# A change to a kernel

A Trainium2 kernel in raw Bass. Each change is traced through the code before it is run; then its result is given, and at the end why.

## The inputs

The reference program's inputs, by name, type and shape:

~~~text
x: float32 [4, 256, 128]
ctx_768: float32 [4, 256, 96]
mask_BxS2_bk0: bool [4, 256]
g_xattn: float32 [1]
g_ffn: float32 [1]
L0_xattn_ln_x_g: float32 [96]
L0_xattn_ln_x_b: float32 [96]
L0_xattn_ln_l_g: float32 [128]
L0_xattn_ln_l_b: float32 [128]
L0_xattn_qn_g: float32 [64]
L0_xattn_kn_g: float32 [64]
L0_xattn_Wq: float32 [128, 128]
L0_xattn_Wkv: float32 [256, 96]
L0_xattn_Wlkv: float32 [256, 128]
L0_xattn_Wo: float32 [128, 128]
L0_xattn_bo: float32 [128]
L0_ffn_expert_sel: float32 [32, 128]
L0_ffn_keys: float32 [32, 128, 64]
L0_ffn_values: float32 [32, 64, 128]
~~~

## The kernel

This version passes the check below. Parts that the changes do not touch are left out, as marked.

~~~python
from contextlib import ExitStack
import numpy as np
import concourse.bass as bass
from concourse import mybir
P = 128
ALU = mybir.AluOpType
ACT = mybir.ActivationFunctionType
F32 = mybir.dt.float32
F32R = mybir.dt.float32r
BF16 = mybir.dt.bfloat16
U8 = mybir.dt.uint8
B, S, D, DC = 4, 256, 128, 96
HEADS, DH = 2, 64
E, F = 32, 64
TOP = 4
SH = 97
EC = E * F // P
QUARTER = EC * P // 4
WARM_UP = 1
RING = 4
WHOLE = 8
NT = B * S // P
BT = S // P
KT = 2 * BT
HALF = 2
HB = B // HALF
HT = NT // HALF
HN = HT * P
SLOTS = 6
NR = KT * HEADS + BT * HEADS
LN_EPS = 1e-5
RMS_EPS = 1e-8
BIG = 2.0 ** 100
SATURATED = 16.6355323
SENTINEL = -3.0e38
TAKEN = -1.0e38
WOA = D + 1
PE_ORDER = """
    warm 0, warm 1, warm 2, warm 3, warm 4, warm 5, warm 6, warm 7, warm 8, warm 9, warm 10, warm 11, warm 12,
# ... lines 40 to 42 left out
    turn_qk 2, row_max 1.0, row_max 1.1, vlat 3, vctx 3, project 3, row_max 2.0, row_max 2.1, turn_max 1,
    attend 0.0, attend 0.1, weights 1.0, turn_max 2, turn_qk 3, weights 1.1, weights 2.0, attend 1.0, attend 1.1,
    row_max 3.0, row_max 3.1, turn_max 3, turn_mid 0, weights 2.1, weights 3.0, turn_mid 1, select 0, attend 2.0,
    attend 2.1, select 1, weights 3.1, turn_gates 0, turn_gates 1, attend 3.0, attend 3.1, up 0.0, turn_mid 2,
    up 0.1, up 0.2, up 0.3, down 0.0, up 0.4, down 0.1, up 0.5, select 2, down 0.2, up 0.6, down 0.3, up 0.7,
    down 0.4, up 0.8, down 0.5, turn_mid 3, up 0.9, down 0.6, up 0.10, down 0.7, up 0.11, turn_gates 2, select 3,
    down 0.8, up 0.12, down 0.9, up 0.13, down 0.10, up 0.14, down 0.11, turn_gates 3, up 0.15, down 0.12,
    up 1.0, down 0.13, down 0.14, up 1.1, down 0.15, up 1.2, up 1.3, down 1.0, turn_res 0, turn_res 1,
    turn_res 2, turn_res 3, up 1.4, down 1.1, up 1.5, up 1.6, down 1.2, up 1.7, down 1.3, up 1.8, down 1.4,
    up 1.9, down 1.5, up 1.10, down 1.6, up 1.11, up 1.12, down 1.7, up 1.13, down 1.8, up 1.14, down 1.9,
    up 1.15, down 1.10, down 1.11, down 1.12, down 1.13, down 1.14, down 1.15
"""
DVE_ORDER = """
    stats_in 0, norm_in 0, scale_wo 0, stats_in 1, norm_in 1, stats_in 2, sum_qk 0, norm_in 2, norm_qk 0,
    sum_qk 1, row_max 0.0, row_max 0.1, norm_qk 1, stats_in 3, turn_max 0, norm_in 3, sum_qk 2, norm_qk 2,
    row_max 1.0, row_max 1.1, row_max 2.0, row_max 2.1, turn_max 1, sum_qk 3, norm_qk 3, turn_max 2, out_proj 0,
    stats_mid 0, norm_mid 0, row_max 3.0, row_max 3.1, out_proj 1, stats_mid 1, turn_max 3, turn_mid 0,
    norm_mid 1, turn_mid 1, select 0, select 1, out_proj 2, stats_mid 2, norm_mid 2, up 0.0, out_proj 3, up 0.1,
    turn_mid 2, up 0.2, up 0.3, stats_mid 3, up 0.4, up 0.5, select 2, up 0.6, up 0.7, norm_mid 3, up 0.8,
    up 0.9, split 0.8, turn_mid 3, up 0.10, split 0.9, up 0.11, select 3, split 0.10, up 0.12, split 0.11,
    up 0.13, split 0.12, up 0.14, split 0.13, up 0.15, split 0.14, split 0.15, up 1.0, up 1.1, split 1.0, up 1.2,
    split 1.1, up 1.3, split 1.2, up 1.4, split 1.3, up 1.5, split 1.4, up 1.6, split 1.5, up 1.7, split 1.6,
    up 1.8, split 1.7, up 1.9, finish 0, split 1.8, up 1.10, split 1.9, up 1.11, split 1.10, up 1.12, split 1.11,
    up 1.13, split 1.12, up 1.14, split 1.13, up 1.15, split 1.14, split 1.15, finish 1
"""
ACT_ORDER = """
    stats_in 0, constants 0, norm_in 0, turn_in 0, fold 0, stats_in 1, project 0, stats_in 2, norm_in 1,
    turn_in 1, sum_qk 0, project 1, vlat 0, vctx 0, vlat 1, vctx 1, turn_qk 0, round_qk 0, norm_in 2, turn_in 2,
    split_keys 0, sum_qk 1, split_keys 1, vlat 2, vctx 2, project 2, stats_in 3, split_keys 2, weights 0.0,
    turn_qk 1, round_qk 1, sum_qk 2, norm_in 3, turn_in 3, split_keys 3, weights 0.1, turn_qk 2, round_qk 2,
    vlat 3, vctx 3, project 3, sum_qk 3, weights 1.0, turn_qk 3, round_qk 3, stats_mid 0, weights 1.1,
    weights 2.0, stats_mid 1, turn_mid 0, weights 2.1, weights 3.0, turn_mid 1, select 0, select 1, weights 3.1,
    turn_gates 0, turn_gates 1, stats_mid 2, turn_mid 2, split_values 0, split_values 1, split_values 2,
    split_values 3, stats_mid 3, select 2, split 0.8, turn_mid 3, split 0.9, split 0.10, turn_gates 2, select 3,
    split 0.11, split 0.12, split 0.13, turn_gates 3, split 0.14, split 0.15, split 1.0, split 1.1, turn_res 0,
    turn_res 1, turn_res 2, turn_res 3, split 1.2, split 1.3, split 1.4, split 1.5, split 1.6, split 1.7,
    split 1.8, split 1.9, split 1.10, split 1.11, split 1.12, split 1.13, split 1.14, split 1.15
"""
A_LAT, A_CTX = 0, 4 * DH
A_SEL = A_CTX + HEADS * DH
A_COLS = A_SEL + E
V_LG, V_LB, V_CG, V_CB, V_QG, V_KG, V_GX, V_GF = range(8)
VECS = 8
B_LV, B_CV = 0, HEADS * D
B_WO = B_CV + HEADS * DC
B_COLS = B_WO + HEADS * D
def stages(order):
    for entry in order.split(","):
        stage, at = entry.split()
        at = tuple(int(i) for i in at.split("."))
        yield stage, at if len(at) > 1 else at[0]
def gated_block(nc, x_in, ctx_in, wa_in, wb_in, mask_in, keys_in, values_in, out):
    with ExitStack() as ctx:
        def sb(name, shape, dt=F32):
            return ctx.enter_context(nc.sbuf_tensor(name, shape, dt))
        def sem(name):
            return ctx.enter_context(nc.semaphore(name))
# ... lines 100 to 102 left out
        wa = sb("wa", [P, A_COLS])
        wb = sb("wb", [DH + 1, B_COLS])
        folded = sb("folded", [P, 2 * HEADS * D])
        bo = sb("bo", [P, D])
# ... lines 107 to 119 left out
        bn_in = sb("bn_in", [P, B, KT, 6])
        mv_in = sb("mv_in", [P, B, KT, 2])
        var_in = sb("var_in", [P, B, KT])
        ln_in = sb("ln_in", [P, B, KT])
        rs_in = sb("rs_in", [P, B, 4, KT])
        nb_in = sb("nb_in", [P, B, BT])
        xn = sb("xn", [P, NT, D])
        cn = cx
        inT = sb("inT", [P, SLOTS // 2, B, S])
        xnT, cnT = inT[:, 0, :, :], inT[0:DC, 1, :, :]
        vw = sb("vw", [P, B, KT, HEADS, WOA])
        sq = sb("sq", [P, B, NR, DH])
        ss = sb("ss", [P, B, NR])
        ms = sb("ms", [P, B, NR])
        ln_qk = sb("ln_qk", [P, B, NR])
        rs_qk = sb("rs_qk", [P, B, 4, NR])
        qk = sq
        kT, kT_hi = sb("kT", [P, B, KT * P]), sb("kT_hi", [P, B, KT * P], F32R)
        qT, qT_hi = sb("qT", [P, B, S]), sb("qT_hi", [P, B, S], F32R)
        gq = sb("gq", [P, 1])
        junk = sb("junk", [P, 2, KT * P], BF16)
        mx = sb("mx", [P, B, BT, HEADS])
        shift_c = sb("shift_c", [P, B, BT, SH], BF16)
        prob = sb("prob", [P, 2, HEADS, KT, S])
        rsum = sb("rsum", [P, NT, HEADS])
        x_mid0 = sb("x_mid0", [P, NT, D])
        x_mid = sb("x_mid", [P, NT, D])
        bn_mid = sb("bn_mid", [P, B, BT, 6])
        mv_mid = sb("mv_mid", [P, B, BT, 2])
        ln_mid = sb("ln_mid", [P, B, BT])
        rs_mid = sb("rs_mid", [P, B, 4, BT])
        xm = xn
        xm_hi, xm_lo = sb("xm_hi", [P, B, S], F32R), sb("xm_lo", [P, B, S], F32R)
        logit = sb("logit", [P, NT, E + 8])
        top = sb("top", [P, NT, 8])
        want = sb("want", [P, NT, 8])
        left = sb("left", [P, NT, E + 8])
        exp_l = keys[:, 3 * HN:3 * HN + NT * E].rearrange("p (t e) -> p t e", t=NT)
        one_e = keys[:, 3 * HN + NT * E:4 * HN].rearrange("p (t e) -> p t e", t=NT)
        sig = sb("sig", [P, NT, E])
        gate = sb("gate", [P, NT, E])
        gateT = sb("gateT", [E, B, S])
        gate_rows = nc.dram_tensor("gate_rows", (E, B * S), F32, kind="Internal").ap()
        gated = inT[:, :, :, :].rearrange("p i b s -> p (i b s)").rearrange("p (i n) -> p i n", i=SLOTS)
        hid = keys[:, 0:3 * HN].rearrange("p (i n) -> p i n", i=3)
        hid_hi, hid_lo = sb("hid_hi", [P, RING, HN], F32R), sb("hid_lo", [P, RING, HN], F32R)
        x_midT = xn[:, :, :].rearrange("p (b t) d -> p b (t d)", b=B)
        res = x_mid0[:, :, :].rearrange("p (b t) d -> p b (t d)", b=B)
        bank = [ctx.enter_context(nc.psum_tensor(f"bank{i}", [P, 512], F32)) for i in range(8)]
        H_BANK, ACC_BANK = (0, 1, 2), (3, 7)
        TURN_IN, PROJECT, TURN_QK, ROW_MAX, TURN_MAX, OUT, TURN_MID, SELECT, TURN_GATES = 0, 1, 4, 7, 10, 17, 19, 20, 21
        def bank_of(b, use):
            return bank[2 * b + use % 2]
        def value_bank(b, kind):
            return bank[6 + kind] if b < HB else bank_of(b, 1 - kind)
        def head_bank(b, a):
            return bank[2 * b + a]
        LOADS = (slice(0, BT), slice(BT, 2 * BT), slice(2 * BT, NT))
        in_x = [sem(f"in_x{i}") for i in range(len(LOADS))]
        in_cx = [sem(f"in_cx{i}") for i in range(len(LOADS))]
        in_wa, in_wb, in_bo, in_mask = sem("in_wa"), sem("in_wb"), sem("in_bo"), sem("in_mask")
        in_keys, in_values = sem("in_keys"), sem("in_values")
        out_done = sem("out_done")
        ident_zero, ident_ready, ident_b_ready = sem("ident_zero"), sem("ident_ready"), sem("ident_b_ready")
        ones_ready, zeros_ready, shift_ready = sem("ones_ready"), sem("zeros_ready"), sem("shift_ready")
        sentinels_ready = sem("sentinels_ready")
        keys_lo_ready, values_lo_ready = sem("keys_lo_ready"), sem("values_lo_ready")
        eps_ready, bo_ready, bias_ready = sem("eps_ready"), sem("bo_ready"), sem("bias_ready")
        mask_ready, open_ready, shift_mask_ready, wo_ready = sem("mask_ready"), sem("open_ready"), sem("shift_mask_ready"), sem("wo_ready")
        shift_ones_ready = sem("shift_ones_ready")
        dve_step = sem("dve_step")
        gq_ready, sel_ready = sem("gq_ready"), sem("sel_ready")
        var_ready, nb_ready, xn_ready = sem("var_ready"), sem("nb_ready"), sem("xn_ready")
        ms_ready, qk_ready = sem("ms_ready"), sem("qk_ready")
        max_taken, mx_ready, shift_set = sem("max_taken"), sem("mx_ready"), sem("shift_set")
        mid_ready, var_mid_ready, xm_ready, xm_lo_ready = sem("mid_ready"), sem("var_mid_ready"), sem("xm_ready"), sem("xm_lo_ready")
        logit_ready, gates_ready = sem("logit_ready"), sem("gates_ready")
        hid_ready, hid_lo_ready = sem("hid_ready"), sem("hid_lo_ready")
        res_ready = sem("res_ready")
        keys_hi_ready, values_hi_ready = sem("keys_hi_ready"), sem("values_hi_ready")
        squares_ready, hid_hi_ready = sem("squares_ready"), sem("hid_hi_ready")
        tanh_ready, act_step = sem("tanh_ready"), sem("act_step")
        y0_in, y0_qk, y0_mid = sem("y0_in"), sem("y0_qk"), sem("y0_mid")
        cn_ready = sem("cn_ready")
        inT_ready, qkT_ready, qk_hi_ready = sem("inT_ready"), sem("qkT_ready"), sem("qk_hi_ready")
        fold_ready, vlat_ready, vctx_ready = sem("fold_ready"), sem("vlat_ready"), sem("vctx_ready")
        prob_ready = sem("prob_ready")
        xm_hi_ready, exp_ready, gateT_ready = sem("xm_hi_ready"), sem("exp_ready"), sem("gateT_ready")
# ... lines 208 to 216 left out
        def res_bank(b):
            return bank[4 + b % 3]
        def vec(v):
            return vecs_x[:, v:v + 1]
        block = ctx.enter_context(nc.Block())
        @block.sync
        def _(sp):
            for i, t in enumerate(LOADS):
                cols = slice(VECS + D * t.start if i else 0, VECS + D * t.stop)
                sp.dma_start(vecs_x[:, cols], x_in[:, cols]).then_inc(in_x[i], 16)
                sp.dma_start(cx[:, t, :], ctx_in[:, t, :]).then_inc(in_cx[i], 16)
                if i == 0:
                    sp.dma_start(wa[:, :], wa_in).then_inc(in_wa, 16)
                if i == 1:
                    sp.dma_start(wb[:, :], wb_in).then_inc(in_wb, 16)
                    sp.dma_start(mask_u8[:, :, :].rearrange("p b s -> p (b s)"),
                                 mask_in.to_broadcast([P, B * S])).then_inc(in_mask, 16)
                    sp.dma_start(bo[:, :], wb_in[DH:DH + 1, B_WO:B_WO + D].to_broadcast([P, D])).then_inc(in_bo, 16)
            sp.dma_start(keys[:, :], keys_in).then_inc(in_keys, 16)
            sp.dma_start(values[:, :], values_in).then_inc(in_values, 16)
            sp.wait_ge(shift_ones_ready, 1)
            sp.wait_ge(mask_ready, 1)
            sp.wait_ge(open_ready, 1)
            for row in range(32, SH, DH):
                sp.dma_start(shift_l[row:row + 1, :, :], mask_b[row:row + 1, :, :]).then_inc(shift_mask_ready, 16)
            for h in range(HALF):
# ... lines 243 to 253 left out
                        sp.wait_ge(hid_ready, n - SLOTS + 1)
                    sp.dma_start(gated[:, n % SLOTS, :],
                                 gate_rows[2 * c:2 * c + 2, HN * h:HN * (h + 1)].unsqueeze(0).to_broadcast([F, 2, HN])).then_inc(gated_in[n % SLOTS], 16)
            for b in range(B):
                sp.wait_ge(res_ready, b + 1)
                sp.dma_start(out[:, S * b:S * b + S], res[:, b, :]).then_inc(out_done, 16)
            sp.wait_ge(out_done, 16 * B)
        @block.gpsimd
        def _(pool):
            pool.memset(ident[:, :], 0.0).then_inc(ident_zero, 1)
            pool.wait_ge(ident_zero, 1)
            pool.affine_select(out=ident[:, :], in_=ident[:, :], compare_op=ALU.not_equal, fill=1.0, base=0,
                               pattern=[[-1, P]], channel_multiplier=1).then_inc(ident_ready, 1)
            pool.memset(shift_c[:, :, :, :], 0.0).then_inc(zeros_ready, 1)
            pool.wait_ge(zeros_ready, 1)
            pool.memset(shift_c[:, :, :, 32:SH:64], 1.0).then_inc(shift_ready, 1)
            for b in range(B):
                pool.memset(vw[:, b, :, :, D:D + 1], 1.0).then_inc(ones_ready, 1)
            pool.memset(eps[:, :], LN_EPS).then_inc(eps_ready, 1)
            pool.memset(logit[:, :, E:], SENTINEL).then_inc(sentinels_ready, 1)
            pool.memset(want[:, :, TOP:], SENTINEL).then_inc(sentinels_ready, 1)
            pool.wait_ge(in_mask, 16)
            pool.tensor_scalar(mask_b[:, :, 0:S], mask_u8[:, :, :], BIG, -BIG, ALU.mult, ALU.add).then_inc(mask_ready, 1)
            def low_parts(b, src, hi, lo, hi_ready, lo_ready):
                pool.wait_ge(max_done, BT * HEADS * b + 1)
                for q in range(2 * (b % HB), 2 * (b % HB) + 2):
                    part = slice(QUARTER * q, QUARTER * (q + 1))
                    pool.wait_ge(hi_ready, q + 1)
                    pool.tensor_tensor(lo[:, part], src[:, part], hi[:, part].bitcast(F32), ALU.subtract).then_inc(lo_ready, 1)
            def add_bias(h):
                if h == 0:
                    pool.wait_ge(bo_ready, 1)
                    pool.wait_ge(in_x[1], 16)
                else:
                    pool.wait_ge(in_x[2], 16)
                t = slice(HT * h, HT * h + HT)
                pool.tensor_tensor(x_mid0[:, t, :], x[:, t, :], bo[:, :].unsqueeze(1).to_broadcast([P, HT, D]),
                                   ALU.add).then_inc(bias_ready, 1)
            for b in range(HB):
# ... lines 293 to 297 left out
        def _(dve):
            steps = [0]
            def then(ins):
                steps[0] += 1
                ins.then_inc(dve_step, 1)
                dve.wait_ge(dve_step, steps[0])
            def newton(y, v, w):
                then(dve.scalar_tensor_tensor(w[:, 1, :], y, -0.5, y, ALU.mult, ALU.mult))
                then(dve.tensor_tensor(w[:, 2, :], w[:, 1, :], v, ALU.mult))
                then(dve.scalar_tensor_tensor(w[:, 3, :], w[:, 2, :], 1.5, y, ALU.add, ALU.mult))
            def shift_ones():
                dve.memset(shift_l[:, :, :], 1.0).then_inc(shift_ones_ready, 1)
            def scale_wo():
                dve.wait_ge(in_wb, 16)
                dve.wait_ge(tanh_ready, 1)
                wo = wb[:, B_WO:B_WO + HEADS * D]
                dve.tensor_scalar(wo, wo, tanh_g[0:DH + 1, 0:1], None, ALU.mult).then_inc(wo_ready, 1)
            def stats_in(b):
                dve.wait_ge(in_x[min(b, 2)], 16)
# ... lines 317 to 328 left out
            def norm_in(b):
# ... lines 330 to 338 left out
                if b == 0:
                    dve.tensor_scalar(gq[:, :], vec(V_QG), float(DH) ** -0.5, None, ALU.mult).then_inc(gq_ready, 1)
                    dve.wait_ge(gq_ready, 1)
            def sum_qk(b):
                dve.wait_ge(squares_ready, 2 * (b + 1))
                then(dve.tensor_reduce(ss[:, b, :], sq[:, b, :, :], mybir.AxisListType.X, ALU.add))
                dve.tensor_scalar(ms[:, b, :], ss[:, b, :], 1.0 / DH, RMS_EPS * RMS_EPS, ALU.mult, ALU.max).then_inc(ms_ready, 1)
            def norm_qk(b):
                dve.wait_ge(ms_ready, b + 1)
                dve.wait_ge(y0_qk, b + 1)
                newton(rs_qk[:, b, 0, :], ms[:, b, :], rs_qk[:, b, :, :])
                for lo, hi, src in ((0, KT * HEADS, bank_of(b, PROJECT)[:, :]), (KT * HEADS, NR, bank_of(b, PROJECT + 1)[:, 0:S])):
                    dve.tensor_tensor(qk[:, b, lo:hi, :], src.rearrange("p (r d) -> p r d", d=DH),
                                      rs_qk[:, b, 3, lo:hi].unsqueeze(2).to_broadcast([P, hi - lo, DH]),
                                      ALU.mult).then_inc(qk_ready, 1)
            def row_max(b, t):
                if b == 0 and t == 0:
                    dve.wait_ge(mask_ready, 1)
                    dve.wait_ge(open_ready, 1)
                for i in range(HEADS * t, HEADS * t + HEADS):
                    n = BT * HEADS * b + i
                    dve.wait_ge(max_done, n + 1)
                    if n >= 2:
                        dve.wait_ge(max_taken, n - 1)
                    dve.tensor_tensor_reduce(junk[:, n % 2, :], bank_of(b, ROW_MAX + i)[:, :], mask_b[:, b, :], 1.0, SENTINEL,
                                             ALU.add, ALU.max, mx[:, b, i // HEADS, i % HEADS:i % HEADS + 1]).then_inc(max_taken, 1)
                if t < BT - 1:
                    return
                dve.wait_ge(max_taken, BT * HEADS * (b + 1))
                if b == 0:
                    dve.wait_ge(shift_ready, 1)
                dve.tensor_scalar(shift_c[:, b, :, 0:SH:DH], mx[:, b, :, :], -1.0, None, ALU.mult).then_inc(mx_ready, 1)
            def turn_max(b):
                dve.wait_ge(mxT_done, b + 1)
                dve.tensor_copy(shift_r[:, b, :], bank_of(b, TURN_MAX)[0:SH, :].bitcast(BF16)[:, 0:S]).then_inc(shift_set, 1)
            def out_proj(b):
                for t in range(BT):
# ... lines 376 to 386 left out
                for t in range(BT):
                    j = BT * b + t
                    dve.scalar_tensor_tensor(x_mid[:, j, :], bank_of(b, OUT + t)[:, WOA:WOA + D], rsum[:, j, 1:2],
                                             x_mid0[:, j, :], ALU.mult, ALU.add).then_inc(mid_ready, 1)
            def stats_mid(b):
                dve.wait_ge(mid_ready, BT * (b + 1))
                for t in range(BT):
                    last = dve.bn_stats(bn_mid[:, b, t, :], x_mid[:, BT * b + t, :])
                then(last)
                for t in range(BT):
                    dve.bn_aggr(mv_mid[:, b, t, :], bn_mid[:, b, t, :]).then_inc(var_mid_ready, 1)
            def norm_mid(b):
                dve.wait_ge(var_mid_ready, BT * (b + 1))
                dve.wait_ge(y0_mid, b + 1)
# ... lines 401 to 408 left out
                if b == 0:
# ... lines 410 to 412 left out
                    dve.tensor_tensor(sel_lo[:, :], wa[:, A_SEL:A_SEL + E], sel_hi[:, :].bitcast(F32),
                                      ALU.subtract).then_inc(sel_ready, 1)
            def turn_mid(b):
                dve.wait_ge(xm_hi_ready, b + 1)
                dve.tensor_tensor(xm_lo[:, b, :], bank_of(b, TURN_MID)[:, 0:S], xm_hi[:, b, :].bitcast(F32),
                                  ALU.subtract).then_inc(xm_lo_ready, 1)
            def select(b):
                t = slice(BT * b, BT * b + BT)
                tiles = range(BT * b, BT * b + BT)
# ... lines 422 to 436 left out
                dve.scalar_tensor_tensor(gate[:, t, :], left[:, t, 0:E], TAKEN, sig[:, t, :],
                                         ALU.is_lt, ALU.mult).then_inc(gates_ready, 1)
            def up(h, c):
                n = EC * h + c
                dve.wait_ge(up_done, n + 1)
                dve.wait_ge(gated_in[n % SLOTS], 16 * (n // SLOTS + 1))
                free_hid(n - 3)
                dve.scalar_tensor_tensor(hid[:, n % 3, :], bank[H_BANK[n % len(H_BANK)]][:, :], 0.0, gated[:, n % SLOTS, :],
                                         ALU.max, ALU.mult).then_inc(hid_ready, 1)
            def free_hid(n):
                if 0 <= n < WHOLE:
                    dve.wait_ge(down_done, n + 1)
                elif n >= WHOLE:
                    dve.wait_ge(hid_hi_ready, n - WHOLE + 1)
                    dve.wait_ge(hid_lo_ready, n - WHOLE + 1)
            def split(h, c):
                n = EC * h + c
                m = n - WHOLE
                dve.wait_ge(hid_ready, n + 1)
                dve.wait_ge(hid_hi_ready, m + 1)
                if m >= RING:
                    dve.wait_ge(down_done, n - RING + 1)
                dve.tensor_tensor(hid_lo[:, m % RING, :], hid[:, n % 3, :], hid_hi[:, m % RING, :].bitcast(F32),
                                  ALU.subtract).then_inc(hid_lo_ready, 1)
            def finish(h):
                for b in range(HB * h, HB * h + HB):
                    dve.wait_ge(midT_ready, b + 1)
                    dve.wait_ge(down_done, EC * (h + 1))
                    dve.scalar_tensor_tensor(res[:, b, :], bank[ACC_BANK[h]][:, S * (b % HB):S * (b % HB) + S],
                                             tanh_g[:, 1:2], x_midT[:, b, :], ALU.mult, ALU.add).then_inc(res_ready, 1)
            run = {"stats_in": stats_in, "norm_in": norm_in, "sum_qk": sum_qk, "norm_qk": norm_qk,
                   "stats_mid": stats_mid, "row_max": lambda at: row_max(*at), "turn_max": turn_max, "split": lambda at: split(*at),
                   "out_proj": out_proj, "norm_mid": norm_mid, "turn_mid": turn_mid, "select": select,
                   "scale_wo": lambda at: scale_wo(), "up": lambda at: up(*at), "finish": finish}
            shift_ones()
            for stage, at in stages(DVE_ORDER):
                run[stage](at)
        @block.scalar
        def _(act):
            steps = [0]
            def start_rsqrt(y0, ln, v, ready, bias=0.0):
                steps[0] += 1
                act.activation(ln, v, ACT.Ln, bias=bias).then_inc(act_step, 1)
                act.wait_ge(act_step, steps[0])
                act.activation(y0, ln, ACT.Exp, scale=-0.5).then_inc(ready, 1)
            def stats_in(b):
                if b == 0:
                    act.wait_ge(in_x[0], 16)
                    act.activation(tanh_g[:, :], vecs_x[:, V_GX:V_GF + 1], ACT.Tanh).then_inc(tanh_ready, 1)
                    act.preload_act_table_set("natural_log_exp_and_others")
                act.wait_ge(var_ready, b + 1)
                start_rsqrt(rs_in[:, b, 0, :], ln_in[:, b, :], var_in[:, b, :], y0_in)
            def norm_in(b):
                act.wait_ge(nb_ready, b + 1)
                for t in range(BT):
                    j = BT * b + t
                    act.activation(cn[:, j, :], cx[:, j, :], ACT.Identity, bias=nb_in[:, b, t:t + 1],
                                   scale=rs_in[:, b, 3, BT + t:BT + t + 1]).then_inc(cn_ready, 1)
            def constants(i):
                act.wait_ge(ident_ready, 1)
                act.activation(ident_b[:, :], ident[:, :], ACT.Copy).then_inc(ident_b_ready, 1)
                act.activation(mask_b[:, :, S:], ident[:, 0:1].unsqueeze(2).to_broadcast([P, B, S]), ACT.Copy,
                               scale=0.0).then_inc(open_ready, 1)
                act.wait_ge(in_bo, 16)
                act.activation(bo[:, :], bo[:, :], ACT.Copy, scale=tanh_g[:, 0:1]).then_inc(bo_ready, 1)
            def turn_in(b):
                bk = bank_of(b, TURN_IN)
                act.wait_ge(inT_done, b + 1)
                act.activation(xnT[:, b, :], bk[:, 0:S], ACT.Identity, bias=vec(V_LB), scale=vec(V_LG)).then_inc(inT_ready, 1)
                act.activation(cnT[0:DC, b, :], bk[0:DC, S:2 * S], ACT.Identity, bias=vec(V_CB)[0:DC], scale=vec(V_CG)[0:DC]).then_inc(inT_ready, 1)
            def project(b):
                act.wait_ge(proj_done, 2 * b + 1)
                act.activation(sq[:, b, 0:KT * HEADS, :].rearrange("p r d -> p (r d)"), bank_of(b, PROJECT)[:, :],
                               ACT.Square).then_inc(squares_ready, 1)
                act.wait_ge(proj_done, 2 * b + 2)
                act.activation(sq[:, b, KT * HEADS:NR, :].rearrange("p r d -> p (r d)"), bank_of(b, PROJECT + 1)[:, 0:S],
                               ACT.Square).then_inc(squares_ready, 1)
            def fold(i):
                act.wait_ge(fold_done, 1)
                act.activation(folded[:, 0:HEADS * D], bank[7][:, 0:HEADS * D], ACT.Copy).then_inc(fold_ready, 1)
                act.activation(folded[0:DC, HEADS * D:], bank[7][0:DC, HEADS * D:], ACT.Copy).then_inc(fold_ready, 1)
            def vlat(b):
                act.wait_ge(vlat_done, b + 1)
                act.activation(vw[:, b, BT:, :, 0:D], value_bank(b, 0)[:, :].rearrange("p (t a d) -> p t a d", t=BT, a=HEADS),
                               ACT.Copy).then_inc(vlat_ready, 1)
            def vctx(b):
                act.wait_ge(vctx_done, b + 1)
                act.activation(vw[:, b, 0:BT, :, 0:D], value_bank(b, 1)[:, :].rearrange("p (t a d) -> p t a d", t=BT, a=HEADS),
                               ACT.Copy).then_inc(vctx_ready, 1)
            def split_keys(q):
                if q == 0:
                    act.wait_ge(in_keys, 16)
                act.activation(k_hi[:, QUARTER * q:QUARTER * (q + 1)], keys[:, QUARTER * q:QUARTER * (q + 1)],
                               ACT.Copy).then_inc(keys_hi_ready, 1)
            def split_values(q):
                if q == 0:
                    act.wait_ge(in_values, 16)
                act.activation(v_hi[:, QUARTER * q:QUARTER * (q + 1)], values[:, QUARTER * q:QUARTER * (q + 1)],
                               ACT.Copy).then_inc(values_hi_ready, 1)
            def sum_qk(b):
                act.wait_ge(ms_ready, b + 1)
                start_rsqrt(rs_qk[:, b, 0, :], ln_qk[:, b, :], ms[:, b, :], y0_qk)
            def turn_qk(b):
                if b == 0:
                    act.wait_ge(gq_ready, 1)
                act.wait_ge(qkT_done, 2 * b + 1)
                act.activation(qT[:, b, :], bank_of(b, TURN_QK + 1)[:, 0:S], ACT.Copy, scale=gq[:, :]).then_inc(qkT_ready, 1)
                act.wait_ge(qkT_done, 2 * b + 2)
                act.activation(kT[:, b, :], bank_of(b, TURN_QK)[:, :], ACT.Copy, scale=vec(V_KG)).then_inc(qkT_ready, 1)
            def round_qk(b):
                act.wait_ge(qkT_ready, 2 * b + 1)
                act.activation(qT_hi[:, b, :], qT[:, b, :], ACT.Copy).then_inc(qk_hi_ready, 1)
                act.wait_ge(qkT_ready, 2 * b + 2)
                act.activation(kT_hi[:, b, :], kT[:, b, :], ACT.Copy).then_inc(qk_hi_ready, 1)
            def weights(b, i):
                for a in range(HEADS):
                    act.wait_ge(score_done, HEADS * (2 * b + i) + a + 1)
                    if b >= 2 and i == 0 and a == 0:
                        act.wait_ge(attend_done, BT * (b - 1))
                    act.activation(prob[:, b % 2, a, 2 * i:2 * i + 2, :],
                                   head_bank(b, a)[:, :].rearrange("p (t s) -> p t s", t=2),
                                   ACT.Exp).then_inc(prob_ready, 1)
            def stats_mid(b):
                if b == 0:
                    act.wait_ge(eps_ready, 1)
                act.wait_ge(var_mid_ready, BT * (b + 1))
                start_rsqrt(rs_mid[:, b, 0, :], ln_mid[:, b, :], mv_mid[:, b, :, 1], y0_mid, eps[:, 0:1])
            def turn_mid(b):
                act.wait_ge(xmT_done, b + 1)
                act.activation(xm_hi[:, b, :], bank_of(b, TURN_MID)[:, 0:S], ACT.Copy).then_inc(xm_hi_ready, 1)
            def select(b):
                t = slice(BT * b, BT * b + BT)
                if b == 0:
                    act.wait_ge(keys_lo_ready, EC * P // QUARTER)
                act.wait_ge(logit_ready, b + 1)
                act.activation(exp_l[:, t, :], logit[:, t, 0:E], ACT.Exp, scale=-1.0).then_inc(exp_ready, 1)
            def turn_gates(b):
                act.wait_ge(gateT_done, b + 1)
                act.activation(gateT[:, b, :], bank_of(b, TURN_GATES)[0:E, 0:S], ACT.Copy).then_inc(gateT_ready, 1)
            def split(h, c):
                n = EC * h + c
                m = n - WHOLE
                act.wait_ge(hid_ready, n + 1)
                if m >= RING:
                    act.wait_ge(down_done, n - RING + 1)
                act.activation(hid_hi[:, m % RING, :], hid[:, n % 3, :], ACT.Copy).then_inc(hid_hi_ready, 1)
            def turn_res(b):
                act.wait_ge(midT_done, b + 1)
                act.wait_ge(xmT_done, b + 1)
                act.activation(x_midT[:, b, :], res_bank(b)[:, 0:S], ACT.Copy).then_inc(midT_ready, 1)
            run = {"constants": constants, "stats_in": stats_in, "norm_in": norm_in, "turn_in": turn_in, "project": project, "sum_qk": sum_qk, "turn_qk": turn_qk, "round_qk": round_qk,
                   "split_keys": split_keys, "split_values": split_values, "split": lambda at: split(*at),
                   "weights": lambda at: weights(*at), "fold": fold, "vlat": vlat, "vctx": vctx, "stats_mid": stats_mid,
                   "turn_mid": turn_mid, "select": select, "turn_gates": turn_gates,
                   "turn_res": turn_res}
            for stage, at in stages(ACT_ORDER):
                run[stage](at)
        @block.tensor
        def _(pe):
            def half(t, h):
                return t[:, HB * h:HB * h + HB, :].rearrange("p b s -> p (b s)")
            def product(o, lhs, rhs, start, stop):
                (lh, ll), (rh, rl) = lhs, rhs
                pe.matmul(o, ll, rh, start=start, stop=False)
                pe.matmul(o, lh, rl, start=False, stop=False)
                return pe.matmul(o, lh, rh, start=False, stop=stop)
            def warm(i):
                if i == 0:
                    pe.wait_ge(ident_ready, 1)
                for _ in range(WARM_UP):
                    pe.matmul(bank[5][:, 0:P], ident[:, :], ident[:, :], start=True, stop=True)
            def turn_in(b):
                bk = bank_of(b, TURN_IN)
                if b == 3:
                    pe.wait_ge(vlat_ready, HB)
                pe.wait_ge(xn_ready, BT * (b + 1))
                for t in range(BT):
                    pe.transpose(bk[:, P * t:P * t + P], xn[:, BT * b + t, :], ident[:, :])
                pe.wait_ge(cn_ready, BT * (b + 1))
                for t in range(BT):
                    last = pe.transpose(bk[0:DC, S + P * t:S + P * t + P], cn[:, BT * b + t, :], ident[:, :])
                last.then_inc(inT_done, 1)
            def project(b):
# ... lines 620 to 624 left out
                for t in range(BT):
                    last = pe.matmul(bank_of(b, PROJECT)[:, 4 * DH * t:4 * DH * (t + 1)], xnT[:, b, P * t:P * t + P],
                                     wa[:, A_LAT:A_CTX], start=True, stop=True)
                last.then_inc(proj_done, 1)
# ... lines 629 to 631 left out
                for t in range(BT):
                    last = pe.matmul(bank_of(b, PROJECT + 1)[:, P * t:P * t + P], cnT[0:DC, b, P * t:P * t + P],
                                     wa[0:DC, A_CTX:A_SEL], start=True, stop=True)
                last.then_inc(proj_done, 1)
            def fold(i):
                pe.wait_ge(wo_ready, 1)
                for a in range(HEADS):
                    wo = wb[:, B_WO + D * a:B_WO + D * a + D]
                    pe.matmul(bank[7][:, D * a:D * a + D], wb[:, B_LV + D * a:B_LV + D * a + D], wo, start=True, stop=True)
                    last = pe.matmul(bank[7][0:DC, D * (HEADS + a):D * (HEADS + a) + D],
                                     wb[:, B_CV + DC * a:B_CV + DC * (a + 1)], wo, start=True, stop=True)
                last.then_inc(fold_done, 1)
            def vlat(b):
                pe.wait_ge(fold_ready, 2)
                pe.wait_ge(inT_ready, 2 * b + 1)
                if b == 1:
                    pe.wait_ge(vlat_ready, 1)
                if b == 3:
                    pe.wait_ge(vctx_ready, HB)
                bk = value_bank(b, 0)
                for t in range(BT):
                    last = pe.matmul(bk[:, HEADS * D * t:HEADS * D * (t + 1)], xnT[:, b, P * t:P * t + P],
                                     folded[:, 0:HEADS * D], start=True, stop=True)
                last.then_inc(vlat_done, 1)
            def vctx(b):
                if b == 1:
                    pe.wait_ge(vctx_ready, 1)
                pe.wait_ge(fold_ready, 2)
                pe.wait_ge(inT_ready, 2 * b + 2)
                bk = value_bank(b, 1)
                for t in range(BT):
                    last = pe.matmul(bk[:, HEADS * D * t:HEADS * D * (t + 1)], cnT[:, b, P * t:P * t + P],
                                     folded[0:DC, HEADS * D:], start=True, stop=True)
                last.then_inc(vctx_done, 1)
            def turn_qk(b):
                pe.wait_ge(qk_ready, 2 * b + 1)
                for t in range(BT):
                    src = qk[:, b, 4 * t:4 * t + HEADS, :].rearrange("p a d -> p (a d)")
                    last = pe.transpose(bank_of(b, TURN_QK + 1)[:, P * t:P * t + P], src, ident[:, :])
                last.then_inc(qkT_done, 1)
                pe.wait_ge(qk_ready, 2 * b + 2)
                for t in range(KT):
                    first = KT * HEADS + HEADS * t if t < BT else 4 * (t - BT) + HEADS
                    src = qk[:, b, first:first + HEADS, :].rearrange("p a d -> p (a d)")
                    last = pe.transpose(bank_of(b, TURN_QK)[:, P * t:P * t + P], src, ident[:, :])
                last.then_inc(qkT_done, 1)
            def row_max(b, t):
                if t == 0:
                    pe.wait_ge(qk_hi_ready, 2 * (b + 1))
                for i in range(HEADS * t, HEADS * t + HEADS):
                    n, a = BT * HEADS * b + i, i % HEADS
                    if i >= 2:
                        pe.wait_ge(max_taken, n - 1)
                    rows = slice(DH * a, DH * a + DH)
                    pe.matmul(bank_of(b, ROW_MAX + i)[:, :], qT_hi[rows, b, P * t:P * t + P], kT_hi[rows, b, :],
                              start=True, stop=True).then_inc(max_done, 1)
            def turn_max(b):
                if b == 0:
                    pe.wait_ge(ident_b_ready, 1)
                pe.wait_ge(mx_ready, b + 1)
                bk = bank_of(b, TURN_MAX)[0:SH, :].bitcast(BF16)
                for t in range(BT):
                    last = pe.transpose(bk[:, P * t:P * t + P], shift_c[:, b, t, :], ident_b[:, :])
                last.then_inc(mxT_done, 1)
            def weights(b, i):
                n = HEADS * b + i
                if n == 0:
                    pe.wait_ge(shift_mask_ready, 16 * HEADS)
                if i == 0:
                    pe.wait_ge(shift_set, b + 1)
                else:
                    pe.wait_ge(prob_ready, 2 * n)
                for t in range(2 * i, 2 * i + 2):
                    cols, keys_t = slice(S * (t % 2), S * (t % 2) + S), slice(P * t, P * t + P)
                    rows = [slice(DH * a, DH * a + DH) for a in range(HEADS)]
                    o = [head_bank(b, a)[:, cols] for a in range(HEADS)]
                    for a in range(HEADS):
                        shift = slice(DH * a, DH * a + 33)
                        pe.matmul(o[a], shift_l[shift, b, keys_t], shift_r[shift, b, :], start=True, stop=False)
                    for a in range(HEADS):
                        last = pe.matmul(o[a], kT[rows[a], b, keys_t], qT[rows[a], b, :], start=False, stop=True)
                        if t == 2 * i + 1:
                            last.then_inc(score_done, 1)
            def attend(b, t):
                if b == 0:
                    pe.wait_ge(ones_ready, B)
                pe.wait_ge(vlat_ready, b + 1)
                pe.wait_ge(vctx_ready, b + 1)
                pe.wait_ge(prob_ready, 2 * HEADS * (b + 1))
                for a in range(HEADS):
                    for j in range(KT):
                        last = pe.matmul(bank_of(b, OUT + t)[:, WOA * a:WOA * a + WOA], prob[:, b % 2, a, j, P * t:P * t + P],
                                         vw[:, b, j, a, :], start=(j == 0), stop=(j == KT - 1))
                last.then_inc(attend_done, 1)
            def turn_mid(b):
                for t in range(BT):
                    j = BT * b + t
                    pe.wait_ge(xm_ready, j + 1)
                    last = pe.transpose(bank_of(b, TURN_MID)[:, P * t:P * t + P], xm[:, j, :], ident[:, :])
                last.then_inc(xmT_done, 1)
            def select(b):
                if b == 0:
                    pe.wait_ge(sel_ready, 2)
                pe.wait_ge(xm_hi_ready, b + 1)
                pe.wait_ge(xm_lo_ready, b + 1)
                for t in range(BT):
                    tt = slice(P * t, P * t + P)
                    last = product(bank_of(b, SELECT)[:, E * t:E * t + E], (xm_hi[:, b, tt], xm_lo[:, b, tt]),
                                   (sel_hi[:, :], sel_lo[:, :]), True, True)
                last.then_inc(logit_done, 1)
            def turn_gates(b):
                pe.wait_ge(gates_ready, b + 1)
                for t in range(BT):
                    last = pe.transpose(bank_of(b, TURN_GATES)[0:E, P * t:P * t + P], gate[:, BT * b + t, :], ident[:, :])
                last.then_inc(gateT_done, 1)
            def up(h, c):
                n = EC * h + c
                cc = slice(P * c, P * c + P)
                if h == 0 and c % 4 == 0:
                    pe.wait_ge(keys_lo_ready, c // 4 + 1)
                if c == 0:
# ... lines 753 to 764 left out
            def down(h, c):
                n = EC * h + c
                cc = slice(P * c, P * c + P)
                if n == 0:
                    pe.wait_ge(in_values, 16)
                if n < WHOLE:
                    pe.wait_ge(hid_ready, n + 1)
                    last = pe.matmul(bank[ACC_BANK[h]][:, :], values[:, cc], hid[:, n % 3, :],
                                     start=(c == 0), stop=(c == EC - 1))
                else:
                    m = n - WHOLE
                    if c % 4 == 0 and n < WHOLE + EC:
                        pe.wait_ge(values_lo_ready, c // 4 + 1)
                    pe.wait_ge(hid_hi_ready, m + 1)
# ... lines 779 to 781 left out
                last.then_inc(down_done, 1)
            def turn_res(b):
                pe.wait_ge(mid_ready, BT * (b + 1))
                if b == 1:
                    pe.wait_ge(gateT_ready, HB + 1)
                else:
                    pe.wait_ge(logit_ready, HB + 1 if b != 2 else B)
                if b == 3:
                    pe.wait_ge(midT_ready, 1)
                for t in range(BT):
                    last = pe.transpose(res_bank(b)[:, P * t:P * t + P], x_mid[:, BT * b + t, :], ident[:, :])
                last.then_inc(midT_done, 1)
# ... lines 794 to 799 left out
def kernel(**inputs):
# ... lines 801 to 804 left out
    def tiles(t):
        return np.ascontiguousarray(t.reshape(NT, P, t.shape[-1]).transpose(1, 0, 2))
# ... lines 807 to 823 left out
        rows = slice(P + DH * h, P + DH * h + DH)
# ... lines 825 to 838 left out
    args = [nc.dram_tensor(n, v.shape, mybir.dt.from_np(v.dtype), kind="ExternalInput").ap() for n, v in arrays.items()]
    out = nc.dram_tensor("out", (D, B * S), F32, kind="ExternalOutput").ap()
# ... lines 841 to 844 left out
~~~

## The check

Each version is built for the chip and then run in the instruction-level simulator with its race detector on. The run must end, and the outputs must be finite and agree with the reference within bounds. A version can fail by a data race, a semaphore race, a deadlock, NaN or inf, wrong values, a read of memory that it has not written, or a refusal by the build. The simulator fills memory that was never written with NaN and refuses most reads of bytes that still belong to an earlier tile.

## Change 1, to the kernel above

~~~diff
--- before.py
+++ after.py
@@ -18,7 +18,7 @@
 QUARTER = EC * P // 4
 WARM_UP = 1
 RING = 4
-WHOLE = 8
+WHOLE = 4
 NT = B * S // P
 BT = S // P
 KT = 2 * BT
@@ -58,12 +58,13 @@
     row_max 1.0, row_max 1.1, row_max 2.0, row_max 2.1, turn_max 1, sum_qk 3, norm_qk 3, turn_max 2, out_proj 0,
     stats_mid 0, norm_mid 0, row_max 3.0, row_max 3.1, out_proj 1, stats_mid 1, turn_max 3, turn_mid 0,
     norm_mid 1, turn_mid 1, select 0, select 1, out_proj 2, stats_mid 2, norm_mid 2, up 0.0, out_proj 3, up 0.1,
-    turn_mid 2, up 0.2, up 0.3, stats_mid 3, up 0.4, up 0.5, select 2, up 0.6, up 0.7, norm_mid 3, up 0.8,
-    up 0.9, split 0.8, turn_mid 3, up 0.10, split 0.9, up 0.11, select 3, split 0.10, up 0.12, split 0.11,
-    up 0.13, split 0.12, up 0.14, split 0.13, up 0.15, split 0.14, split 0.15, up 1.0, up 1.1, split 1.0, up 1.2,
-    split 1.1, up 1.3, split 1.2, up 1.4, split 1.3, up 1.5, split 1.4, up 1.6, split 1.5, up 1.7, split 1.6,
-    up 1.8, split 1.7, up 1.9, finish 0, split 1.8, up 1.10, split 1.9, up 1.11, split 1.10, up 1.12, split 1.11,
-    up 1.13, split 1.12, up 1.14, split 1.13, up 1.15, split 1.14, split 1.15, finish 1
+    turn_mid 2, up 0.2, up 0.3, stats_mid 3, up 0.4, up 0.5, split 0.4, select 2, up 0.6, split 0.5, up 0.7,
+    norm_mid 3, split 0.6, up 0.8, split 0.7, up 0.9, split 0.8, turn_mid 3, up 0.10, split 0.9, up 0.11,
+    select 3, split 0.10, up 0.12, split 0.11, up 0.13, split 0.12, up 0.14, split 0.13, up 0.15, split 0.14,
+    split 0.15, up 1.0, up 1.1, split 1.0, up 1.2, split 1.1, up 1.3, split 1.2, up 1.4, split 1.3, up 1.5,
+    split 1.4, up 1.6, split 1.5, up 1.7, split 1.6, up 1.8, split 1.7, up 1.9, finish 0, split 1.8, up 1.10,
+    split 1.9, up 1.11, split 1.10, up 1.12, split 1.11, up 1.13, split 1.12, up 1.14, split 1.13, up 1.15,
+    split 1.14, split 1.15, finish 1
 """
 ACT_ORDER = """
     stats_in 0, constants 0, norm_in 0, turn_in 0, fold 0, stats_in 1, project 0, stats_in 2, norm_in 1,
@@ -73,10 +74,11 @@
     vlat 3, vctx 3, project 3, sum_qk 3, weights 1.0, turn_qk 3, round_qk 3, stats_mid 0, weights 1.1,
     weights 2.0, stats_mid 1, turn_mid 0, weights 2.1, weights 3.0, turn_mid 1, select 0, select 1, weights 3.1,
     turn_gates 0, turn_gates 1, stats_mid 2, turn_mid 2, split_values 0, split_values 1, split_values 2,
-    split_values 3, stats_mid 3, select 2, split 0.8, turn_mid 3, split 0.9, split 0.10, turn_gates 2, select 3,
-    split 0.11, split 0.12, split 0.13, turn_gates 3, split 0.14, split 0.15, split 1.0, split 1.1, turn_res 0,
-    turn_res 1, turn_res 2, turn_res 3, split 1.2, split 1.3, split 1.4, split 1.5, split 1.6, split 1.7,
-    split 1.8, split 1.9, split 1.10, split 1.11, split 1.12, split 1.13, split 1.14, split 1.15
+    split_values 3, stats_mid 3, split 0.4, select 2, split 0.5, split 0.6, split 0.7, split 0.8, turn_mid 3,
+    split 0.9, split 0.10, turn_gates 2, select 3, split 0.11, split 0.12, split 0.13, turn_gates 3, split 0.14,
+    split 0.15, split 1.0, split 1.1, turn_res 0, turn_res 1, turn_res 2, turn_res 3, split 1.2, split 1.3,
+    split 1.4, split 1.5, split 1.6, split 1.7, split 1.8, split 1.9, split 1.10, split 1.11, split 1.12,
+    split 1.13, split 1.14, split 1.15
 """
 A_LAT, A_CTX = 0, 4 * DH
 A_SEL = A_CTX + HEADS * DH
@@ -135,7 +137,7 @@
         rs_qk = sb("rs_qk", [P, B, 4, NR])
         qk = sq
         kT, kT_hi = sb("kT", [P, B, KT * P]), sb("kT_hi", [P, B, KT * P], F32R)
-        qT, qT_hi = sb("qT", [P, B, S]), sb("qT_hi", [P, B, S], F32R)
+        qT = sb("qT", [P, B, S])
         gq = sb("gq", [P, 1])
         junk = sb("junk", [P, 2, KT * P], BF16)
         mx = sb("mx", [P, B, BT, HEADS])
@@ -163,6 +165,7 @@
         gated = inT[:, :, :, :].rearrange("p i b s -> p (i b s)").rearrange("p (i n) -> p i n", i=SLOTS)
         hid = keys[:, 0:3 * HN].rearrange("p (i n) -> p i n", i=3)
         hid_hi, hid_lo = sb("hid_hi", [P, RING, HN], F32R), sb("hid_lo", [P, RING, HN], F32R)
+        qT_hi = hid_lo[:, :, :].rearrange("p i n -> p (i n)").rearrange("p (b a s) -> p b a s", b=B, a=HEADS)
         x_midT = xn[:, :, :].rearrange("p (b t) d -> p b (t d)", b=B)
         res = x_mid0[:, :, :].rearrange("p (b t) d -> p b (t d)", b=B)
         bank = [ctx.enter_context(nc.psum_tensor(f"bank{i}", [P, 512], F32)) for i in range(8)]
@@ -186,7 +189,7 @@
         keys_lo_ready, values_lo_ready = sem("keys_lo_ready"), sem("values_lo_ready")
         eps_ready, bo_ready, bias_ready = sem("eps_ready"), sem("bo_ready"), sem("bias_ready")
         mask_ready, open_ready, shift_mask_ready, wo_ready = sem("mask_ready"), sem("open_ready"), sem("shift_mask_ready"), sem("wo_ready")
-        shift_ones_ready = sem("shift_ones_ready")
+        shift_ones_ready, pads_ready = sem("shift_ones_ready"), sem("pads_ready")
         dve_step = sem("dve_step")
         gq_ready, sel_ready = sem("gq_ready"), sem("sel_ready")
         var_ready, nb_ready, xn_ready = sem("var_ready"), sem("nb_ready"), sem("xn_ready")
@@ -269,6 +272,11 @@
             pool.memset(shift_c[:, :, :, 32:SH:64], 1.0).then_inc(shift_ready, 1)
             for b in range(B):
                 pool.memset(vw[:, b, :, :, D:D + 1], 1.0).then_inc(ones_ready, 1)
+            pool.wait_ge(shift_ready, 1)
+            pool.wait_ge(ones_ready, B)
+            for a in range(HEADS):
+                pool.memset(qT_hi[DH - DH * a:P - DH * a, :, a, :].bitcast(F32), 0.0).then_inc(pads_ready, 1)
+                pool.wait_ge(pads_ready, a + 1)
             pool.memset(eps[:, :], LN_EPS).then_inc(eps_ready, 1)
             pool.memset(logit[:, :, E:], SENTINEL).then_inc(sentinels_ready, 1)
             pool.memset(want[:, :, TOP:], SENTINEL).then_inc(sentinels_ready, 1)
@@ -545,7 +553,9 @@
                 act.activation(kT[:, b, :], bank_of(b, TURN_QK)[:, :], ACT.Copy, scale=vec(V_KG)).then_inc(qkT_ready, 1)
             def round_qk(b):
                 act.wait_ge(qkT_ready, 2 * b + 1)
-                act.activation(qT_hi[:, b, :], qT[:, b, :], ACT.Copy).then_inc(qk_hi_ready, 1)
+                for a in range(HEADS):
+                    rows = slice(DH * a, DH * a + DH)
+                    act.activation(qT_hi[rows, b, a, :], qT[rows, b, :], ACT.Copy).then_inc(qk_hi_ready, 1)
                 act.wait_ge(qkT_ready, 2 * b + 2)
                 act.activation(kT_hi[:, b, :], kT[:, b, :], ACT.Copy).then_inc(qk_hi_ready, 1)
             def weights(b, i):
@@ -676,14 +686,15 @@
                     last = pe.transpose(bank_of(b, TURN_QK)[:, P * t:P * t + P], src, ident[:, :])
                 last.then_inc(qkT_done, 1)
             def row_max(b, t):
+                if b == 0 and t == 0:
+                    pe.wait_ge(pads_ready, HEADS)
                 if t == 0:
-                    pe.wait_ge(qk_hi_ready, 2 * (b + 1))
+                    pe.wait_ge(qk_hi_ready, (HEADS + 1) * (b + 1))
                 for i in range(HEADS * t, HEADS * t + HEADS):
                     n, a = BT * HEADS * b + i, i % HEADS
                     if i >= 2:
                         pe.wait_ge(max_taken, n - 1)
-                    rows = slice(DH * a, DH * a + DH)
-                    pe.matmul(bank_of(b, ROW_MAX + i)[:, :], qT_hi[rows, b, P * t:P * t + P], kT_hi[rows, b, :],
+                    pe.matmul(bank_of(b, ROW_MAX + i)[:, :], qT_hi[:, b, a, P * t:P * t + P], kT_hi[:, b, :],
                               start=True, stop=True).then_inc(max_done, 1)
             def turn_max(b):
                 if b == 0:
~~~

### Trace

1. The diff in order.
- `WHOLE` 8→4: moves the line between fp32 `down` chunks and split ones; touches `free_hid`, both `split`s and `down`.
- `DVE_ORDER`: adds `split 0.4`..`split 0.7` and shifts nearby entries; `hid`, `hid_hi`, `hid_lo`, `hid_lo_ready`.
- `ACT_ORDER`: adds the same four; `hid_hi`, `hid_hi_ready`.
- `qT_hi` loses its own buffer and becomes a `(b a s)` view of `hid_lo`.
- New semaphore `pads_ready`; Pool zeroes half of the partitions for each head.
- `round_qk`: two per-head copies in place of one; `qk_hi_ready` rises 3 per batch.
- PE `row_max`: waits for `pads_ready` and the new count, and contracts over 128 partitions instead of 64.

2. Shape of the view. `hid_lo` is [128, 4, 512], 2048 elements per partition. The view is b=4, a=2, s=256, also 2048. Batch b occupies 512·b to 512·b+511, exactly `hid_lo` slot b. The dtype stays F32R. Removing the old `qT_hi` frees 4 KiB per partition, so space only shrinks. One more semaphore is added.

3. Are all bytes of `qT_hi[:, b, a, ...]` written before PE reads them? Pool memset for a=0 covers partitions 64:128, all b, a=0; for a=1 it covers 0:64, a=1. ACT writes partitions 0:64 for a=0 and 64:128 for a=1. Together they tile the buffer, and the two writers are disjoint, so no ordering between Pool and ACT is needed. PE waits `pads_ready` ≥ 2 before the first read, and `qk_hi_ready` ≥ 3(b+1).

4. Semaphore counts. `round_qk` gives two q increments and one k increment: 3, 6, 9, 12 after b=0..3. PE waits 3, 6, 9, 12. Only ACT increments this semaphore, in order. `qT` is read after `wait_ge(qkT_ready, 2 * b + 1)`, as before. `pads_ready` is incremented only by Pool, which waits for each one. The added `shift_ready` and `ones_ready` waits follow Pool's own increments (1 and B=4), so they are satisfiable without another engine.

5. Operand legality. The activations start at partitions 0 and 64, with the same start on input and output; the per-head scale is absent. The memset is on SBUF, where Pool may write. The matmul has stationary [128,128] and moving [128,512], whose output fills one bank. `kT_hi[:, b, :]` is written on all 128 partitions by `round_qk`. Could the fp32 bitcast of the memset make a F32R operand unrounded? Zero is the same bits in either form; whether the builder demands a F32R-typed producer for every operand byte is not stated by the Trainium skill. That is a remaining uncertainty, not a shown fault.

6. Value of the row maximum. For head a the rows of the other head in the stationary operand are 0, and `kT_hi` there is finite, so the sum over 128 partitions is the sum over 64. The result is the same score.

7. Does `split` overwrite `qT_hi` while PE still reads it? The first write of `hid_lo` is DVE `split 0.4`, m=0, slot 0 = batch 0. In `DVE_ORDER`, `row_max 3.1` comes long before it, and DVE `row_max` executes `wait_ge(max_done, n + 1)` up to n=15, value 16. These increments are on the matmuls, so all reads of `qT_hi` have completed. PE itself waited for ACT's and Pool's writes before those matmuls, so the earlier writes are ordered too. Other printed readers of `qT_hi`: `weights` uses `qT` and `kT`, not the view.

8. `free_hid` at the new edge. `up` n calls `free_hid(n - 3)`.
- n=3..6: waits `down_done` 1..4, for fp32 chunks 0..3.
- n=7: chunk 4, waits `hid_hi_ready` 1 and `hid_lo_ready` 1; `split 0.4` precedes `up 0.7` on DVE.
- n=8: needs 2; `split 0.5` precedes `up 0.7`. n=9: needs 3; `split 0.6` precedes `up 0.8`. n=10: needs 4; `split 0.7` precedes `up 0.9`.
- n=16: needs m=9, `split 0.13`, earlier. n=31: chunk 28, `split 1.12`, which precedes `up 1.14`.

Both readers of the slot are covered.

9. Ring of `hid_hi`/`hid_lo`. m=0..3 (n=4..7) need no wait beyond step 7; `hid_hi` has no alias. m=4 (n=8) waits `down_done` ≥ 5, that is `down 0.4`, the reader of slot 0. m=27 (n=31) waits 28, `down` n=27, which used m=23, slot 3. Correct. `down_done` is incremented once per chunk in PE order.

10. `down` waits. For n=4, c=4: `values_lo_ready` ≥ 2, which covers quarters 0 and 1, and quarter 1 holds chunks 4..7. n=8 waits 3, n=12 waits 4, n=16 (c=0) waits 1. The test `n < WHOLE + EC` ends at 20, after all four quarters were awaited. `in_values` is waited at n=0. The lines of `down` that issue the split product are left out, and so are those where Pool calls `low_parts` for the values.

11. Can the new order stall? Walk around the insertion.
- PE: `up 0.4, down 0.1, up 0.5, select 2, down 0.2, up 0.6, down 0.3, up 0.7, down 0.4, up 0.8, down 0.5, turn_mid 3`.
- DVE `up 0.5` needs `down_done` 3, so PE `select 2` first; that needs `xm_hi_ready` and `xm_lo_ready` 3. ACT `turn_mid 2` and DVE `turn_mid 2` both come earlier.
- ACT `split 0.4` needs `hid_ready` 5, DVE `up 0.4`, which needs `down 0.1`. It sits after ACT `stats_mid 3`, whose DVE part is before `up 0.4`.
- DVE `split 0.4` needs ACT `split 0.4`: met. DVE `select 2` needs ACT `select 2`, next on ACT: met once DVE supplies the logits. The middle of `select` is left out.
- DVE `up 0.6` needs `down 0.3`, which needs `hid_ready` 4: met.

12. Further on.
- ACT `split 0.5`, 0.6, 0.7 need `hid_ready` 6, 7, 8. DVE issues `up 0.6`, `split 0.5`, `up 0.7`, `norm_mid 3`, `split 0.6`, `up 0.8`, `split 0.7`; each DVE split finds its ACT partner waiting only on an earlier `up`.
- ACT `split 0.8` needs `hid_ready` 9 (DVE `up 0.8`) and `down 0.4`, which needs splits 0.4 and `values_lo_ready` 2. ACT's `split_values` 0..3 lie before `split 0.4`, so the source exists.
- PE `turn_mid 3` follows `down 0.5` (needs `split 0.5`) and needs `xm_ready` 8 from DVE `norm_mid 3`, whose ACT input `stats_mid 3` is early. DVE `up 0.9` needs PE `up 0.9`, after that `turn_mid 3`; `norm_mid 3` is already issued. DVE `split 0.8` precedes DVE `turn_mid 3`, and ACT `split 0.8` precedes ACT `turn_mid 3`. No cycle.
- From `up 0.10` on, the order matches the old one; `down 0.6` and `down 0.7` now need splits 0.6 and 0.7, done before `up 0.10`.

13. Accuracy and time of start. Chunks 4..7 now use three hi/lo products as chunks 8 upward do; the printed `product` drops only the lo·lo term. The two halves together have 28 split chunks instead of 24, a slight change. Pool's pads come before `eps_ready` and `mask_ready`, which later consumers await by semaphore, so a delay there costs time only.

14. Weighing. The riskiest new access is DVE's `split 0.4` write into `hid_lo`, over `qT_hi`; it is closed by `dve.wait_ge(max_done, n + 1)` in `row_max`, finished for all batches earlier on DVE. Waits, counts and coverage agree. What remains is the bitcast memset feeding an F32R matmul and the lines left out. The forecast is a pass.

Verdict before the run: it passes the check (chance of passing: 84 in 100).

### Result

The version passed the check.

## Why change 1 passed

A near version failed with a data race:

~~~text
RaceCondition: Serialization hazard (Pool instruction with Q7 core 4 writing SBUF partitions 64-79 then Pool instruction with Q7 core 0 writing SBUF partitions 64-79): the earlier instruction is Pool instruction #13 and engine Pool is only synchronized with Pool instructions through #8 when the current instruction issues; two Q7 cores both reading, or both writing, the same 16 SBUF partitions at the same time can corrupt data and hang the Pool engine (seen on trn2 hardware). Make the Pool engine wait for the earlier instruction's completion before it issues the current one.
Earlier instruction:
[cut]
~~~

From that version to this one:

~~~diff
--- before.py
+++ after.py
@@ -273,4 +273,6 @@
             for b in range(B):
                 pool.memset(vw[:, b, :, :, D:D + 1], 1.0).then_inc(ones_ready, 1)
+            pool.wait_ge(shift_ready, 1)
+            pool.wait_ge(ones_ready, B)
             for a in range(HEADS):
                 pool.memset(qT_hi[DH - DH * a:P - DH * a, :, a, :].bitcast(F32), 0.0).then_inc(pads_ready, 1)
~~~

The place most easily broken is Pool's new pad memset. For a=0, `qT_hi[DH - DH * a:P - DH * a, :, a, :]` starts at partition 64, so by the settled count from the start partition core 0 writes partitions 64-79. The memsets just ahead, of `shift_c` and `vw`, start at partition 0, and there core 4 writes 64-79. The message states the rule: two cores both writing the same 16 partitions at the same time is a hazard, although the buffers differ. The skill page on the GPSIMD engine adds that consecutive Pool instructions are no barrier between cores.

`pool.wait_ge(shift_ready, 1)` and `pool.wait_ge(ones_ready, B)` make Pool wait for those memsets first. The near version lacks exactly these two lines and was refused with core 4 against core 0 on partitions 64-79; the earlier instruction, #13, is likely one of the `vw` memsets. `pool.wait_ge(pads_ready, a + 1)` separates the a=0 pad from the a=1 pad, and the a=1 pad from the `eps` memset.

The alias of `qT_hi` on `hid_lo` holds because DVE's `row_max` waits `max_done` up to 16 before `split 0.4`.

On a chip. No chip run of this version is shown, and a pass in the simulator leaves that open.

The trace in hindsight. The forecast was right, but the trace missed the main risk. Step 4 treats the added `shift_ready` and `ones_ready` waits only as satisfiable, and never asks what they order; step 14 calls `split 0.4` the riskiest access. Steps 7 to 12 do close the alias and the schedule.

Step 8 is right: its wait values and the places of its splits match `free_hid` and `DVE_ORDER`.

The result settles the doubt about the bitcast memset under an F32R matmul for this build. Steps 10 and 11 touched left-out lines of `down` and `select`.

To carry over. When a Pool instruction starting at partition 64 is added after ones starting at partition 0, check that Pool waits for their completion, even where the buffers are disjoint.
